# A change to a kernel

A Trainium2 kernel in Tile. Each change is traced through the code before it is run; then its result is given, and at the end why.

## The inputs

From the reference program:

~~~python
kernel_name = 'mk_decoder_preln_d1_seqx_r2_f0b5b6'
~~~

The reference program's inputs, by name, type and shape:

~~~text
x: float32 [2, 2048, 512]
ctx_1024: float32 [2, 77, 512]
L0_attn_W_q: float32 [512, 512]
L0_attn_W_k: float32 [512, 512]
L0_attn_W_v: float32 [512, 512]
L0_attn_W_o: float32 [512, 512]
L0_ffn_weights: float32 [512, 512]
L0_ffn_scale: float32 [512]
L0_ffn_bias: float32 [512]
~~~

## The kernel

This version passes the check below.

~~~python
import math
from contextlib import ExitStack
import concourse.bass as bass
import concourse.tile as tile
from concourse import mybir
from concourse.masks import make_identity
from concourse._compat import with_exitstack
F32 = mybir.dt.float32
AF = mybir.ActivationFunctionType
ALU = mybir.AluOpType
AX = mybir.AxisListType
P = 128
B, S, D = 2, 2048, 512
H, DK = 16, 32
C = 77
ND = D // P
BLK = 512
NB = S // BLK
CPB = BLK // P
NCH = S // P
SCALE = 1.0 / math.sqrt(DK)
EPS = 1e-5
MAX_VAL = 100.0
GELU_C = math.sqrt(2.0 / math.pi)
@with_exitstack
def decoder_layer(
    ctx: ExitStack,
    tc: tile.TileContext,
    x: bass.AP,
    ctx_kv: bass.AP,
    ctx_t: bass.AP,
    wq_t: bass.AP,
    wk_t: bass.AP,
    wv_t: bass.AP,
    wo_t: bass.AP,
    wf_t: bass.AP,
    f_scale: bass.AP,
    f_bias: bass.AP,
    rope_cos: bass.AP,
    rope_sin: bass.AP,
    out: bass.AP,
):
    nc = tc.nc
    const = ctx.enter_context(tc.tile_pool(name="const", bufs=1))
    kvq = ctx.enter_context(tc.tile_pool(name="kvq", bufs=1))
    xpool = ctx.enter_context(tc.tile_pool(name="xpool", bufs=2))
    espool = ctx.enter_context(tc.tile_pool(name="es", bufs=4))
    work = ctx.enter_context(tc.tile_pool(name="work", bufs=6))
    small = ctx.enter_context(tc.tile_pool(name="small", bufs=2))
    ps_sc = ctx.enter_context(tc.tile_pool(name="ps_sc", bufs=2, space=bass.MemoryType.PSUM))
    ps_acc = ctx.enter_context(tc.tile_pool(name="ps_acc", bufs=1, space=bass.MemoryType.PSUM))
    ps_m = ctx.enter_context(tc.tile_pool(name="ps_m", bufs=2, space=bass.MemoryType.PSUM))
    def load_x(b, blk):
        t = xpool.tile([P, CPB, D], F32, tag="x", name=f"x_{b}_{blk}")
        nc.sync.dma_start(
            t, x[b, blk * BLK : (blk + 1) * BLK, :].rearrange("(c p) d -> p c d", p=P)
        )
        return t
    def load_w(src, name):
        t = const.tile([P, ND, D], F32, tag=name, name=name)
        nc.sync.dma_start(t, src.rearrange("(i p) o -> p i o", p=P))
        return t
    x_first = load_x(0, 0)
    wq = load_w(wq_t, "wq")
    wk = load_w(wk_t, "wk")
    wv = load_w(wv_t, "wv")
    cos = const.tile([P, NCH, DK], F32, tag="cos", name="cos")
    sin = const.tile([P, NCH, DK], F32, tag="sin", name="sin")
    nc.sync.dma_start(cos, rope_cos.rearrange("(c p) d -> p c d", p=P))
    nc.sync.dma_start(sin, rope_sin.rearrange("(c p) d -> p c d", p=P))
    ident = const.tile([P, P], F32, tag="ident", name="ident")
    make_identity(nc, ident)
    ones = const.tile([P, P], F32, tag="ones", name="ones")
    nc.vector.memset(ones, 1.0)
    eps = const.tile([P, 1], F32, tag="eps", name="eps")
    nc.vector.memset(eps, EPS)
    negpads = []
    for i in range(2):
        t = const.tile([P, CPB, P], F32, tag=f"negpad{i}", name=f"negpad{i}")
        nc.gpsimd.memset(t, 0.0)
        negpads.append(t)
    late = {}
    def late_loads():
        late["wo"] = load_w(wo_t, "wo")
        wf = load_w(wf_t, "wf")
        nc.vector.tensor_scalar(wf, wf, 0.0, 2.0, ALU.is_ge, ALU.mult)
        nc.vector.tensor_scalar_add(wf, wf, -1.0)
        late["wf"] = wf
        for name, src in (("fs", f_scale), ("fb", f_bias)):
            t = const.tile([P, D], F32, tag=name, name=name)
            nc.sync.dma_start(t, src.to_broadcast([P, D]))
            late[name] = t
        for b in range(B):
            t = const.tile([C, D], F32, tag=f"ctx{b}", name=f"ctx{b}")
            nc.sync.dma_start(t, ctx_kv[b])
            tt = const.tile([P, ND, C], F32, tag=f"ctxT{b}", name=f"ctxT{b}")
            nc.sync.dma_start(tt, ctx_t[b].rearrange("(i p) c -> p i c", p=P))
            late["ctx", b] = t, tt
    def chunk_stats(xb, c, mv):
        st = small.tile([P, 6], F32, tag="st", name="st", bufs=4)
        nc.vector.bn_stats(st, xb[:, c, :])
        nc.vector.bn_aggr(mv[:, c, :], st)
    def block_rstd(mv):
        rstd = small.tile([P, CPB], F32, tag="rstd", name="rstd")
        nc.scalar.activation(rstd, mv[:, :, 1], AF.Sqrt, bias=eps)
        nc.vector.reciprocal(rstd, rstd)
        return rstd
    def normed_transposed(xb, c, mv, rstd, dst):
        xn = work.tile([P, D], F32, tag="w", name="xn")
        nc.vector.tensor_scalar(
            xn, xb[:, c, :], mv[:, c, 0:1], rstd[:, c : c + 1], ALU.subtract, ALU.mult
        )
        pt = ps_m.tile([P, ND, P], F32, tag="m", name="pt")
        for i in range(ND):
            nc.tensor.transpose(pt[:, i, :], xn[:, i * P : (i + 1) * P], ident)
        nc.scalar.copy(dst, pt)
    def project_batch(b, first):
        q_t, k_t, v_n = [], [], []
        held = None
        def transpose_qk(blk, c, qk):
            pt = ps_sc.tile([P, 2, ND, P], F32, tag="sc", name="ptqk")
            flat = qk.rearrange("p a d -> p (a d)")
            for a in range(2):
                for i in range(ND):
                    j = a * ND + i
                    nc.tensor.transpose(pt[:, a, i, :], flat[:, j * P : (j + 1) * P], ident)
            cols = slice(c * P, (c + 1) * P)
            nc.scalar.copy(q_t[blk][:, :, cols], pt[:, 0])
            nc.vector.tensor_copy(k_t[blk][:, :, cols], pt[:, 1])
        for blk in range(NB):
            xb = first if blk == 0 else nxt
            if blk + 1 < NB:
                nxt = load_x(b, blk + 1)
            q_t.append(kvq.tile([P, ND, BLK], F32, tag=f"q{blk}", name=f"q_{b}_{blk}"))
            k_t.append(kvq.tile([P, ND, BLK], F32, tag=f"k{blk}", name=f"k_{b}_{blk}"))
            mv = small.tile([P, CPB, 2], F32, tag="mv", name="mv")
            for c in range(CPB):
                chunk_stats(xb, c, mv)
            rstd = block_rstd(mv)
            for c in range(CPB):
                ch = blk * CPB + c
                xnt = work.tile([P, ND, P], F32, tag="w", name="xnt")
                normed_transposed(xb, c, mv, rstd, xnt)
                pqk = ps_sc.tile([P, 2, D], F32, tag="sc", name="pqk")
                for a, w in enumerate((wq, wk)):
                    for i in range(ND):
                        nc.tensor.matmul(
                            pqk[:, a, :], xnt[:, i, :], w[:, i, :], start=(i == 0), stop=(i == ND - 1)
                        )
                pv = ps_m.tile([P, D], F32, tag="m", name="pv")
                for i in range(ND):
                    nc.tensor.matmul(pv, xnt[:, i, :], wv[:, i, :], start=(i == 0), stop=(i == ND - 1))
                v = kvq.tile([P, D], F32, tag=f"v{ch}", name=f"v_{b}_{ch}")
                nc.scalar.copy(v, pv)
                v_n.append(v)
                heads = pqk.rearrange("p a (h d) -> p (a h) d", d=DK)
                pairs = pqk.rearrange("p a (h i t) -> p (a h) i t", i=DK // 2, t=2)
                t1 = espool.tile([P, 2, D], F32, tag="es", name="t1")
                t2 = espool.tile([P, 2, D], F32, tag="es", name="t2")
                t2p = t2.rearrange("p a (h i t) -> p (a h) i t", i=DK // 2, t=2)
                sinp = sin[:, ch, :].rearrange("p (i t) -> p i t", t=2)
                nc.vector.tensor_tensor(
                    t1.rearrange("p a (h d) -> p (a h) d", d=DK),
                    heads,
                    cos[:, ch, None, :].to_broadcast([P, 2 * H, DK]),
                    ALU.mult,
                )
                for t in range(2):
                    nc.vector.tensor_tensor(
                        t2p[:, :, :, t],
                        pairs[:, :, :, 1 - t],
                        sinp[:, None, :, t].to_broadcast([P, 2 * H, DK // 2]),
                        ALU.mult,
                    )
                nc.gpsimd.tensor_add(t1, t1, t2)
                if held is not None:
                    transpose_qk(*held)
                held = (blk, c, t1)
                background(1)
        transpose_qk(*held)
        return q_t, k_t, v_n
    def after_attention(b, blk, ot):
        wo, wf, fs, fb = late["wo"], late["wf"], late["fs"], late["fb"]
        ctxn, ctxt = late["ctx", b]
        xb = load_x(b, blk)
        yield
        mv = small.tile([P, CPB, 2], F32, tag="mv", name="mv2")
        for c in range(CPB):
            cols = slice(c * P, (c + 1) * P)
            po = ps_m.tile([P, D], F32, tag="m", name="po")
            for i in range(ND):
                nc.tensor.matmul(po, ot[:, i, cols], wo[:, i, :], start=(i == 0), stop=(i == ND - 1))
            nc.vector.tensor_add(xb[:, c, :], po, xb[:, c, :])
            chunk_stats(xb, c, mv)
            yield
        rstd = block_rstd(mv)
        yield
        for c in range(CPB):
            normed_transposed(xb, c, mv, rstd, ot[:, :, c * P : (c + 1) * P])
            yield
        ph = ps_m.tile([C, BLK], F32, tag="m", name="ph")
        for i in range(ND):
            nc.tensor.matmul(ph, ctxt[:, i, :], ot[:, i, :], start=(i == 0), stop=(i == ND - 1))
        h = work.tile([C, BLK], F32, tag="w", name="h")
        nc.vector.tensor_copy(h, ph)
        u = work.tile([C, BLK], F32, tag="w", name="u")
        nc.gpsimd.tensor_mul(u, h, h)
        nc.gpsimd.tensor_scalar(u, u, 0.044715, 1.0, ALU.mult, ALU.add)
        nc.gpsimd.tensor_mul(u, u, h)
        nc.scalar.activation(u, u, AF.Tanh, scale=GELU_C)
        nc.vector.tensor_scalar(u, u, 1.0, 0.5, ALU.add, ALU.mult)
        nc.gpsimd.tensor_mul(u, u, h)
        yield
        yield
        mv = small.tile([P, CPB, 2], F32, tag="mv", name="mv3")
        for c in range(CPB):
            px = ps_m.tile([P, D], F32, tag="m", name="px")
            nc.tensor.matmul(px, u[:, c * P : (c + 1) * P], ctxn, start=True, stop=True)
            nc.vector.tensor_add(xb[:, c, :], px, xb[:, c, :])
            chunk_stats(xb, c, mv)
            yield
        rstd = block_rstd(mv)
        yield
        for c in range(CPB):
            normed_transposed(xb, c, mv, rstd, ot[:, :, c * P : (c + 1) * P])
            yield
        for c in range(CPB):
            pf = ps_m.tile([P, D], F32, tag="m", name="pf")
            for i in range(ND):
                nc.tensor.matmul(
                    pf, ot[:, i, c * P : (c + 1) * P], wf[:, i, :], start=(i == 0), stop=(i == ND - 1)
                )
            y = work.tile([P, D], F32, tag="w", name="y")
            nc.vector.tensor_mul(y, pf, fs)
            nc.gpsimd.tensor_add(y, y, fb)
            nc.vector.tensor_scalar(y, y, -MAX_VAL, MAX_VAL, ALU.max, ALU.min)
            nc.gpsimd.tensor_add(xb[:, c, :], xb[:, c, :], y)
            r0 = blk * BLK + c * P
            nc.sync.dma_start(out[b, r0 : r0 + P, :], xb[:, c, :])
            yield
    queue = []
    def background(n):
        while queue and n > 0:
            if next(queue[0], queue) is queue:
                queue.pop(0)
            else:
                n -= 1
    def drain():
        while queue:
            background(1)
    def attend_batch(b, q_t, k_t, v_n):
        blocks = [(qb, g) for qb in range(NB) for g in range(ND)]
        state = {}
        def pass1_half(n, u, hp):
            qb, g = blocks[n]
            c, kb = divmod(u, NB)
            mx = state["mx", n]
            ps = ps_sc.tile([P, 2, BLK], F32, tag="sc", name="ps1")
            for j in range(2):
                r = slice((2 * hp + j) * DK, (2 * hp + j + 1) * DK)
                nc.tensor.matmul(
                    ps[:, j, :],
                    q_t[qb][r, g, c * P : (c + 1) * P],
                    k_t[kb][r, g, :],
                    start=True,
                    stop=True,
                )
            nc.vector.tensor_reduce(mx[:, c, 2 * hp : 2 * hp + 2, kb], ps, AX.X, ALU.max)
        def pass1_begin(n):
            state["mx", n] = small.tile([P, CPB, 4, NB], F32, tag="mx", name="mx")
        def pass1_end(n):
            mx = state.pop(("mx", n))
            pad = negpads[n % 2]
            nc.vector.tensor_reduce(
                pad.rearrange("p c (h z) -> p c h z", z=DK)[:, :, :, 0], mx, AX.X, ALU.max, negate=True
            )
            pt = ps_m.tile([P, CPB, P], F32, tag="m", name="ptm")
            for c in range(CPB):
                nc.tensor.transpose(pt[:, c, :], pad[:, c, :], ident)
            neg = small.tile([P, BLK], F32, tag="neg", name="neg")
            nc.vector.tensor_copy(neg, pt.rearrange("p c q -> p (c q)"))
            state["neg", n] = neg
        def pass2_half(n, kc, hp):
            qb, g = blocks[n]
            neg = state["neg", n]
            kb, c = divmod(kc, CPB)
            ps = ps_sc.tile([P, 2, BLK], F32, tag="sc", name="ps2")
            for j in range(2):
                r = slice((2 * hp + j) * DK, (2 * hp + j + 1) * DK)
                nc.tensor.matmul(
                    ps[:, j, :],
                    k_t[kb][r, g, c * P : (c + 1) * P],
                    q_t[qb][r, g, :],
                    start=True,
                    stop=False,
                )
            for j in range(2):
                r0 = (2 * hp + j) * DK
                nc.tensor.matmul(
                    ps[:, j, :], ones[r0 : r0 + 1, :], neg[r0 : r0 + 1, :], start=False, stop=True
                )
            es = espool.tile([P, 2, BLK], F32, tag="es", name="es")
            nc.scalar.activation(es, ps, AF.Exp, scale=SCALE)
            return es
        def weigh(n, kc, pair):
            qb, g = blocks[n]
            if kc == 0:
                state["acc"] = (
                    ps_acc.tile([P, BLK], F32, tag="num", name="num"),
                    ps_acc.tile([P, BLK], F32, tag="den", name="den"),
                )
            num, den = state["acc"]
            for dst, lhs in ((num, v_n[kc]), (den, None)):
                for h in range(4):
                    r = slice(h * DK, (h + 1) * DK)
                    w = ones[:, 0:DK] if lhs is None else lhs[:, g * P + h * DK : g * P + (h + 1) * DK]
                    nc.tensor.matmul(
                        dst[r, :], w, pair[h // 2][:, h % 2, :], start=(kc == 0), stop=(kc == NCH - 1)
                    )
            if kc == NCH - 1:
                finish(n, num, den)
        def finish(n, num, den):
            qb, g = blocks[n]
            nsb = work.tile([P, BLK], F32, tag="w", name="nsb")
            nc.scalar.copy(nsb, num)
            dsb = work.tile([P, BLK], F32, tag="w", name="dsb")
            nc.vector.tensor_copy(dsb, den)
            def piece(i):
                cols = slice(i * P, (i + 1) * P)
                nc.vector.reciprocal(dsb[:, cols], dsb[:, cols])
                nc.gpsimd.tensor_mul(q_t[qb][:, g, cols], nsb[:, cols], dsb[:, cols])
                if i == CPB - 1 and g == ND - 1:
                    queue.append(after_attention(b, qb, q_t[qb]))
            pieces.extend((piece, i) for i in range(CPB))
        pieces = []
        pending = None
        steps = [(n, kc) for n in range(len(blocks)) for kc in range(NCH)]
        pass1_begin(0)
        for u in range(NCH):
            pass1_half(0, u, 0)
            pass1_half(0, u, 1)
            background(1)
        pass1_end(0)
        early = NCH - 2
        for n, kc in steps:
            ahead = []
            if n + 1 < len(blocks):
                if kc == 0:
                    pass1_begin(n + 1)
                if kc < early:
                    ahead = [
                        (u, hp)
                        for u in range(kc * NCH // early, (kc + 1) * NCH // early)
                        for hp in range(2)
                    ]
                elif kc == early:
                    pass1_end(n + 1)
            half = len(ahead) // 2
            for u, hp in ahead[:half]:
                pass1_half(n + 1, u, hp)
            first = pass2_half(n, kc, 0)
            if pending is not None:
                weigh(*pending)
            for u, hp in ahead[half:]:
                pass1_half(n + 1, u, hp)
            pair = (first, pass2_half(n, kc, 1))
            pending = (n, kc, pair)
            if pieces:
                f, i = pieces.pop(0)
                f(i)
            elif kc % 2 == 0:
                background(1)
        weigh(*pending)
        while pieces:
            f, i = pieces.pop(0)
            f(i)
    for b in range(B):
        qkv = project_batch(b, x_first if b == 0 else x_next)
        if b == 0:
            late_loads()
        drain()
        attend_batch(b, *qkv)
        if b + 1 < B:
            x_next = load_x(b + 1, 0)
    drain()
def kernel(**inputs):
    import numpy as _np
    import concourse.bacc as _bacc
    import concourse.tile as _tile
    from concourse import mybir as _mybir
    from concourse.bass_utils import run_bass_kernel_spmd as _run
    f32 = _np.float32
    inv_freq = f32(1.0) / _np.power(f32(10000.0), _np.arange(0, DK, 2, dtype=f32) / f32(DK))
    angle = _np.arange(S, dtype=f32)[:, None] * inv_freq.astype(f32)
    sin = _np.sin(angle)
    def flipped(name):
        a = _np.asarray(inputs[name])
        return _np.swapaxes(a, -1, -2)
    given = {
        "x": inputs["x"],
        "ctx": inputs["ctx_1024"],
        "ctx_t": flipped("ctx_1024"),
        "wq_t": flipped("L0_attn_W_q"),
        "wk_t": flipped("L0_attn_W_k"),
        "wv_t": flipped("L0_attn_W_v"),
        "wo_t": flipped("L0_attn_W_o"),
        "wf_t": flipped("L0_ffn_weights"),
        "f_scale": _np.asarray(inputs["L0_ffn_scale"]).reshape(1, D),
        "f_bias": _np.asarray(inputs["L0_ffn_bias"]).reshape(1, D),
        "rope_cos": _np.repeat(_np.cos(angle), 2, axis=1),
        "rope_sin": _np.stack([-sin, sin], axis=-1).reshape(S, DK),
    }
    nc = _bacc.Bacc("TRN2", target_bir_lowering=False, num_devices=1)
    arrays, args = {}, []
    for name, a in given.items():
        a = _np.ascontiguousarray(a)
        arrays[f"in_{name}_dram"] = a
        args.append(
            nc.dram_tensor(f"in_{name}_dram", a.shape, _mybir.dt.from_np(a.dtype), kind="ExternalInput").ap()
        )
    args.append(nc.dram_tensor("out_0_dram", (B, S, D), F32, kind="ExternalOutput").ap())
    with _tile.TileContext(nc) as tc:
        decoder_layer(tc, *args)
    r = _run(nc, [arrays], core_ids=[0])
    return r.results[0]["out_0_dram"]
~~~

## The check

Each version is built for the chip and then run in the instruction-level simulator with its race detector on. The run must end, and the outputs must be finite and agree with the reference within bounds. A version can fail by a data race, a semaphore race, a deadlock, NaN or inf, wrong values, a read of memory that it has not written, or a refusal by the build. The simulator fills memory that was never written with NaN and refuses most reads of bytes that still belong to an earlier tile. Tile gives a tile its slot at its first write; tiles of one tag take their slots in the order in which the code first writes them, while other ready work may be reordered; a deadlock over slots is found when the kernel is built. The race detector takes semaphore waits and drains, with what follows from them, as order. Queue order serves between TensorE's matmuls and transposes, except in the row-tile case below; on another engine it does not order a compute instruction's write after an earlier compute instruction's read, whatever the distance. It also counts as data races, when nothing orders them, two engines on one PSUM bank and 32-partition quadrant, reads included; two matmuls from different row tiles of one tiling mode into one bank and quadrant; and two Pool instructions in which different Q7 cores both read or both write the same 16 partitions, the cores being counted from each operand's start partition. A wait on an engine's compute instruction covers its earlier compute instructions. Most reads of SBUF or PSUM bytes last written under another tensor's name are refused, padding included.

## Change 1, to the kernel above

~~~diff
--- before.py
+++ after.py
@@ -43,42 +43,33 @@
     nc = tc.nc
     const = ctx.enter_context(tc.tile_pool(name="const", bufs=1))
     kvq = ctx.enter_context(tc.tile_pool(name="kvq", bufs=1))
-    xpool = ctx.enter_context(tc.tile_pool(name="xpool", bufs=2))
-    espool = ctx.enter_context(tc.tile_pool(name="es", bufs=4))
-    work = ctx.enter_context(tc.tile_pool(name="work", bufs=6))
+    xpool = ctx.enter_context(tc.tile_pool(name="xpool", bufs=6))
+    spool = ctx.enter_context(tc.tile_pool(name="spool", bufs=5))
+    work = ctx.enter_context(tc.tile_pool(name="work", bufs=4))
     small = ctx.enter_context(tc.tile_pool(name="small", bufs=2))
-    ps_sc = ctx.enter_context(tc.tile_pool(name="ps_sc", bufs=2, space=bass.MemoryType.PSUM))
-    ps_acc = ctx.enter_context(tc.tile_pool(name="ps_acc", bufs=1, space=bass.MemoryType.PSUM))
-    ps_m = ctx.enter_context(tc.tile_pool(name="ps_m", bufs=2, space=bass.MemoryType.PSUM))
-    def load_x(b, blk):
-        t = xpool.tile([P, CPB, D], F32, tag="x", name=f"x_{b}_{blk}")
-        nc.sync.dma_start(
-            t, x[b, blk * BLK : (blk + 1) * BLK, :].rearrange("(c p) d -> p c d", p=P)
-        )
+    ps_s = ctx.enter_context(tc.tile_pool(name="ps_s", bufs=3, space=bass.MemoryType.PSUM))
+    ps_acc = ctx.enter_context(tc.tile_pool(name="ps_acc", bufs=2, space=bass.MemoryType.PSUM))
+    ps_m = ctx.enter_context(tc.tile_pool(name="ps_m", bufs=3, space=bass.MemoryType.PSUM))
+    def load_x(b, ch):
+        t = xpool.tile([P, D], F32, tag="x", name=f"x_{b}_{ch}")
+        nc.sync.dma_start(t, x[b, ch * P : (ch + 1) * P, :])
         return t
     def load_w(src, name):
         t = const.tile([P, ND, D], F32, tag=name, name=name)
         nc.sync.dma_start(t, src.rearrange("(i p) o -> p i o", p=P))
         return t
-    x_first = load_x(0, 0)
+    x_next = [load_x(0, 0), load_x(0, 1)]
     wq = load_w(wq_t, "wq")
     wk = load_w(wk_t, "wk")
     wv = load_w(wv_t, "wv")
-    cos = const.tile([P, NCH, DK], F32, tag="cos", name="cos")
-    sin = const.tile([P, NCH, DK], F32, tag="sin", name="sin")
+    cos = const.tile([P, NCH, DK // 2], F32, tag="cos", name="cos")
+    sin = const.tile([P, NCH, DK // 2], F32, tag="sin", name="sin")
     nc.sync.dma_start(cos, rope_cos.rearrange("(c p) d -> p c d", p=P))
     nc.sync.dma_start(sin, rope_sin.rearrange("(c p) d -> p c d", p=P))
     ident = const.tile([P, P], F32, tag="ident", name="ident")
     make_identity(nc, ident)
-    ones = const.tile([P, P], F32, tag="ones", name="ones")
-    nc.vector.memset(ones, 1.0)
     eps = const.tile([P, 1], F32, tag="eps", name="eps")
     nc.vector.memset(eps, EPS)
-    negpads = []
-    for i in range(2):
-        t = const.tile([P, CPB, P], F32, tag=f"negpad{i}", name=f"negpad{i}")
-        nc.gpsimd.memset(t, 0.0)
-        negpads.append(t)
     late = {}
     def late_loads():
         late["wo"] = load_w(wo_t, "wo")
@@ -90,113 +81,99 @@
             t = const.tile([P, D], F32, tag=name, name=name)
             nc.sync.dma_start(t, src.to_broadcast([P, D]))
             late[name] = t
-        for b in range(B):
-            t = const.tile([C, D], F32, tag=f"ctx{b}", name=f"ctx{b}")
-            nc.sync.dma_start(t, ctx_kv[b])
-            tt = const.tile([P, ND, C], F32, tag=f"ctxT{b}", name=f"ctxT{b}")
-            nc.sync.dma_start(tt, ctx_t[b].rearrange("(i p) c -> p i c", p=P))
-            late["ctx", b] = t, tt
-    def chunk_stats(xb, c, mv):
-        st = small.tile([P, 6], F32, tag="st", name="st", bufs=4)
-        nc.vector.bn_stats(st, xb[:, c, :])
-        nc.vector.bn_aggr(mv[:, c, :], st)
-    def block_rstd(mv):
-        rstd = small.tile([P, CPB], F32, tag="rstd", name="rstd")
-        nc.scalar.activation(rstd, mv[:, :, 1], AF.Sqrt, bias=eps)
+    def load_ctx(b):
+        t = const.tile([C, D], F32, tag="ctx", name=f"ctx_{b}")
+        nc.sync.dma_start(t, ctx_kv[b])
+        tt = const.tile([P, ND, C], F32, tag="ctxT", name=f"ctxT_{b}")
+        nc.sync.dma_start(tt, ctx_t[b].rearrange("(i p) c -> p i c", p=P))
+        late["ctx"] = t, tt
+    def chunk_stats(xc, mv):
+        st = small.tile([P, 6], F32, tag="st", name="st")
+        nc.vector.bn_stats(st, xc)
+        nc.vector.bn_aggr(mv, st)
+    def rstd_of(var, n):
+        rstd = small.tile([P, n], F32, tag=f"rstd{n}", name="rstd")
+        nc.scalar.activation(rstd, var, AF.Sqrt, bias=eps)
         nc.vector.reciprocal(rstd, rstd)
         return rstd
-    def normed_transposed(xb, c, mv, rstd, dst):
+    def normed_transposed(xc, mean, rstd, dst):
         xn = work.tile([P, D], F32, tag="w", name="xn")
-        nc.vector.tensor_scalar(
-            xn, xb[:, c, :], mv[:, c, 0:1], rstd[:, c : c + 1], ALU.subtract, ALU.mult
-        )
+        nc.vector.tensor_scalar(xn, xc, mean, rstd, ALU.subtract, ALU.mult)
         pt = ps_m.tile([P, ND, P], F32, tag="m", name="pt")
         for i in range(ND):
             nc.tensor.transpose(pt[:, i, :], xn[:, i * P : (i + 1) * P], ident)
         nc.scalar.copy(dst, pt)
-    def project_batch(b, first):
+    def project_batch(b, ahead):
         q_t, k_t, v_n = [], [], []
         held = None
-        def transpose_qk(blk, c, qk):
-            pt = ps_sc.tile([P, 2, ND, P], F32, tag="sc", name="ptqk")
-            flat = qk.rearrange("p a d -> p (a d)")
-            for a in range(2):
+        def transpose_qk(ch, qk):
+            blk, c = divmod(ch, CPB)
+            cols = slice(c * P, (c + 1) * P)
+            for a, (t, copy) in enumerate(((q_t, nc.scalar.copy), (k_t, nc.vector.tensor_copy))):
+                pt = ps_m.tile([P, ND, P], F32, tag="m", name="ptqk")
                 for i in range(ND):
-                    j = a * ND + i
-                    nc.tensor.transpose(pt[:, a, i, :], flat[:, j * P : (j + 1) * P], ident)
-            cols = slice(c * P, (c + 1) * P)
-            nc.scalar.copy(q_t[blk][:, :, cols], pt[:, 0])
-            nc.vector.tensor_copy(k_t[blk][:, :, cols], pt[:, 1])
-        for blk in range(NB):
-            xb = first if blk == 0 else nxt
-            if blk + 1 < NB:
-                nxt = load_x(b, blk + 1)
-            q_t.append(kvq.tile([P, ND, BLK], F32, tag=f"q{blk}", name=f"q_{b}_{blk}"))
-            k_t.append(kvq.tile([P, ND, BLK], F32, tag=f"k{blk}", name=f"k_{b}_{blk}"))
-            mv = small.tile([P, CPB, 2], F32, tag="mv", name="mv")
-            for c in range(CPB):
-                chunk_stats(xb, c, mv)
-            rstd = block_rstd(mv)
-            for c in range(CPB):
-                ch = blk * CPB + c
-                xnt = work.tile([P, ND, P], F32, tag="w", name="xnt")
-                normed_transposed(xb, c, mv, rstd, xnt)
-                pqk = ps_sc.tile([P, 2, D], F32, tag="sc", name="pqk")
-                for a, w in enumerate((wq, wk)):
-                    for i in range(ND):
-                        nc.tensor.matmul(
-                            pqk[:, a, :], xnt[:, i, :], w[:, i, :], start=(i == 0), stop=(i == ND - 1)
-                        )
-                pv = ps_m.tile([P, D], F32, tag="m", name="pv")
+                    nc.tensor.transpose(pt[:, i, :], qk[:, a, i * P : (i + 1) * P], ident)
+                copy(t[blk][:, :, cols], pt)
+        for ch in range(NCH):
+            xc = ahead.pop(0)
+            if ch + 2 < NCH:
+                ahead.append(load_x(b, ch + 2))
+            blk, c = divmod(ch, CPB)
+            if c == 0:
+                q_t.append(kvq.tile([P, ND, BLK], F32, tag=f"q{blk}", name=f"q_{b}_{blk}"))
+                k_t.append(kvq.tile([P, ND, BLK], F32, tag=f"k{blk}", name=f"k_{b}_{blk}"))
+            mv = small.tile([P, 2], F32, tag="mv1", name="mv")
+            chunk_stats(xc, mv)
+            rstd = rstd_of(mv[:, 1:2], 1)
+            xnt = work.tile([P, ND, P], F32, tag="w", name="xnt")
+            normed_transposed(xc, mv[:, 0:1], rstd, xnt)
+            pq = ps_s.tile([P, D], F32, tag="s", name="pq")
+            pk = ps_s.tile([P, D], F32, tag="s", name="pk")
+            pv = ps_s.tile([P, D], F32, tag="s", name="pv")
+            for dst, w in ((pq, wq), (pk, wk), (pv, wv)):
                 for i in range(ND):
-                    nc.tensor.matmul(pv, xnt[:, i, :], wv[:, i, :], start=(i == 0), stop=(i == ND - 1))
-                v = kvq.tile([P, D], F32, tag=f"v{ch}", name=f"v_{b}_{ch}")
-                nc.scalar.copy(v, pv)
-                v_n.append(v)
-                heads = pqk.rearrange("p a (h d) -> p (a h) d", d=DK)
-                pairs = pqk.rearrange("p a (h i t) -> p (a h) i t", i=DK // 2, t=2)
-                t1 = espool.tile([P, 2, D], F32, tag="es", name="t1")
-                t2 = espool.tile([P, 2, D], F32, tag="es", name="t2")
-                t2p = t2.rearrange("p a (h i t) -> p (a h) i t", i=DK // 2, t=2)
-                sinp = sin[:, ch, :].rearrange("p (i t) -> p i t", t=2)
-                nc.vector.tensor_tensor(
-                    t1.rearrange("p a (h d) -> p (a h) d", d=DK),
-                    heads,
-                    cos[:, ch, None, :].to_broadcast([P, 2 * H, DK]),
-                    ALU.mult,
+                    nc.tensor.matmul(dst, xnt[:, i, :], w[:, i, :], start=(i == 0), stop=(i == ND - 1))
+            v = kvq.tile([P, D], F32, tag=f"v{ch}", name=f"v_{b}_{ch}")
+            nc.scalar.copy(v, pv)
+            v_n.append(v)
+            r = spool.tile([P, 2, 2, D], F32, tag="s", name="r")
+            half = [P, H, DK // 2]
+            cs = cos[:, ch, None, :, None].to_broadcast(half + [2])
+            sn = sin[:, ch, None, :].to_broadcast(half)
+            for a, src in enumerate((pq, pk)):
+                pairs = src.rearrange("p (h i t) -> p h i t", i=DK // 2, t=2)
+                t1 = r[:, 0, a, :].rearrange("p (h i t) -> p h i t", i=DK // 2, t=2)
+                t2 = r[:, 1, a, :].rearrange("p (h i t) -> p h i t", i=DK // 2, t=2)
+                nc.vector.tensor_tensor(t1, pairs, cs, ALU.mult)
+                nc.vector.scalar_tensor_tensor(
+                    t2[:, :, :, 0], pairs[:, :, :, 1], -1.0, sn, ALU.mult, ALU.mult
                 )
-                for t in range(2):
-                    nc.vector.tensor_tensor(
-                        t2p[:, :, :, t],
-                        pairs[:, :, :, 1 - t],
-                        sinp[:, None, :, t].to_broadcast([P, 2 * H, DK // 2]),
-                        ALU.mult,
-                    )
-                nc.gpsimd.tensor_add(t1, t1, t2)
-                if held is not None:
-                    transpose_qk(*held)
-                held = (blk, c, t1)
-                background(1)
+                nc.vector.tensor_tensor(t2[:, :, :, 1], pairs[:, :, :, 0], sn, ALU.mult)
+            nc.gpsimd.tensor_add(r[:, 0], r[:, 0], r[:, 1])
+            if held is not None:
+                transpose_qk(*held)
+            held = (ch, r[:, 0])
+            background(1)
         transpose_qk(*held)
         return q_t, k_t, v_n
     def after_attention(b, blk, ot):
         wo, wf, fs, fb = late["wo"], late["wf"], late["fs"], late["fb"]
-        ctxn, ctxt = late["ctx", b]
-        xb = load_x(b, blk)
+        ctxn, ctxt = late["ctx"]
+        chunks = [slice(c * P, (c + 1) * P) for c in range(CPB)]
+        xs = [load_x(b, blk * CPB + c) for c in range(CPB)]
         yield
         mv = small.tile([P, CPB, 2], F32, tag="mv", name="mv2")
-        for c in range(CPB):
-            cols = slice(c * P, (c + 1) * P)
+        for c, cols in enumerate(chunks):
             po = ps_m.tile([P, D], F32, tag="m", name="po")
             for i in range(ND):
                 nc.tensor.matmul(po, ot[:, i, cols], wo[:, i, :], start=(i == 0), stop=(i == ND - 1))
-            nc.vector.tensor_add(xb[:, c, :], po, xb[:, c, :])
-            chunk_stats(xb, c, mv)
-            yield
-        rstd = block_rstd(mv)
+            nc.vector.tensor_add(xs[c], po, xs[c])
+            chunk_stats(xs[c], mv[:, c, :])
+            yield
+        rstd = rstd_of(mv[:, :, 1], CPB)
         yield
-        for c in range(CPB):
-            normed_transposed(xb, c, mv, rstd, ot[:, :, c * P : (c + 1) * P])
+        for c, cols in enumerate(chunks):
+            normed_transposed(xs[c], mv[:, c, 0:1], rstd[:, c : c + 1], ot[:, :, cols])
             yield
         ph = ps_m.tile([C, BLK], F32, tag="m", name="ph")
         for i in range(ND):
@@ -211,32 +188,29 @@
         nc.vector.tensor_scalar(u, u, 1.0, 0.5, ALU.add, ALU.mult)
         nc.gpsimd.tensor_mul(u, u, h)
         yield
+        mv = small.tile([P, CPB, 2], F32, tag="mv", name="mv3")
+        for c, cols in enumerate(chunks):
+            px = ps_m.tile([P, D], F32, tag="m", name="px")
+            nc.tensor.matmul(px, u[:, cols], ctxn, start=True, stop=True)
+            nc.vector.tensor_add(xs[c], px, xs[c])
+            chunk_stats(xs[c], mv[:, c, :])
+            yield
+        rstd = rstd_of(mv[:, :, 1], CPB)
         yield
-        mv = small.tile([P, CPB, 2], F32, tag="mv", name="mv3")
-        for c in range(CPB):
-            px = ps_m.tile([P, D], F32, tag="m", name="px")
-            nc.tensor.matmul(px, u[:, c * P : (c + 1) * P], ctxn, start=True, stop=True)
-            nc.vector.tensor_add(xb[:, c, :], px, xb[:, c, :])
-            chunk_stats(xb, c, mv)
-            yield
-        rstd = block_rstd(mv)
-        yield
-        for c in range(CPB):
-            normed_transposed(xb, c, mv, rstd, ot[:, :, c * P : (c + 1) * P])
-            yield
-        for c in range(CPB):
+        for c, cols in enumerate(chunks):
+            normed_transposed(xs[c], mv[:, c, 0:1], rstd[:, c : c + 1], ot[:, :, cols])
+            yield
+        for c, cols in enumerate(chunks):
             pf = ps_m.tile([P, D], F32, tag="m", name="pf")
             for i in range(ND):
-                nc.tensor.matmul(
-                    pf, ot[:, i, c * P : (c + 1) * P], wf[:, i, :], start=(i == 0), stop=(i == ND - 1)
-                )
+                nc.tensor.matmul(pf, ot[:, i, cols], wf[:, i, :], start=(i == 0), stop=(i == ND - 1))
             y = work.tile([P, D], F32, tag="w", name="y")
             nc.vector.tensor_mul(y, pf, fs)
             nc.gpsimd.tensor_add(y, y, fb)
             nc.vector.tensor_scalar(y, y, -MAX_VAL, MAX_VAL, ALU.max, ALU.min)
-            nc.gpsimd.tensor_add(xb[:, c, :], xb[:, c, :], y)
+            nc.gpsimd.tensor_add(xs[c], xs[c], y)
             r0 = blk * BLK + c * P
-            nc.sync.dma_start(out[b, r0 : r0 + P, :], xb[:, c, :])
+            nc.sync.dma_start(out[b, r0 : r0 + P, :], xs[c])
             yield
     queue = []
     def background(n):
@@ -249,139 +223,116 @@
         while queue:
             background(1)
     def attend_batch(b, q_t, k_t, v_n):
-        blocks = [(qb, g) for qb in range(NB) for g in range(ND)]
-        state = {}
-        def pass1_half(n, u, hp):
-            qb, g = blocks[n]
-            c, kb = divmod(u, NB)
-            mx = state["mx", n]
-            ps = ps_sc.tile([P, 2, BLK], F32, tag="sc", name="ps1")
-            for j in range(2):
-                r = slice((2 * hp + j) * DK, (2 * hp + j + 1) * DK)
-                nc.tensor.matmul(
-                    ps[:, j, :],
-                    q_t[qb][r, g, c * P : (c + 1) * P],
-                    k_t[kb][r, g, :],
-                    start=True,
-                    stop=True,
-                )
-            nc.vector.tensor_reduce(mx[:, c, 2 * hp : 2 * hp + 2, kb], ps, AX.X, ALU.max)
-        def pass1_begin(n):
-            state["mx", n] = small.tile([P, CPB, 4, NB], F32, tag="mx", name="mx")
-        def pass1_end(n):
-            mx = state.pop(("mx", n))
-            pad = negpads[n % 2]
-            nc.vector.tensor_reduce(
-                pad.rearrange("p c (h z) -> p c h z", z=DK)[:, :, :, 0], mx, AX.X, ALU.max, negate=True
-            )
-            pt = ps_m.tile([P, CPB, P], F32, tag="m", name="ptm")
-            for c in range(CPB):
-                nc.tensor.transpose(pt[:, c, :], pad[:, c, :], ident)
-            neg = small.tile([P, BLK], F32, tag="neg", name="neg")
-            nc.vector.tensor_copy(neg, pt.rearrange("p c q -> p (c q)"))
-            state["neg", n] = neg
-        def pass2_half(n, kc, hp):
-            qb, g = blocks[n]
-            neg = state["neg", n]
-            kb, c = divmod(kc, CPB)
-            ps = ps_sc.tile([P, 2, BLK], F32, tag="sc", name="ps2")
-            for j in range(2):
-                r = slice((2 * hp + j) * DK, (2 * hp + j + 1) * DK)
-                nc.tensor.matmul(
-                    ps[:, j, :],
-                    k_t[kb][r, g, c * P : (c + 1) * P],
-                    q_t[qb][r, g, :],
-                    start=True,
-                    stop=False,
-                )
-            for j in range(2):
-                r0 = (2 * hp + j) * DK
-                nc.tensor.matmul(
-                    ps[:, j, :], ones[r0 : r0 + 1, :], neg[r0 : r0 + 1, :], start=False, stop=True
-                )
-            es = espool.tile([P, 2, BLK], F32, tag="es", name="es")
-            nc.scalar.activation(es, ps, AF.Exp, scale=SCALE)
-            return es
-        def weigh(n, kc, pair):
-            qb, g = blocks[n]
-            if kc == 0:
-                state["acc"] = (
-                    ps_acc.tile([P, BLK], F32, tag="num", name="num"),
-                    ps_acc.tile([P, BLK], F32, tag="den", name="den"),
-                )
-            num, den = state["acc"]
-            for dst, lhs in ((num, v_n[kc]), (den, None)):
-                for h in range(4):
-                    r = slice(h * DK, (h + 1) * DK)
-                    w = ones[:, 0:DK] if lhs is None else lhs[:, g * P + h * DK : g * P + (h + 1) * DK]
+        pairs = [
+            (qb, g, c, hp) for qb in range(NB) for g in range(ND) for c in range(CPB) for hp in range(2)
+        ]
+        units = {}
+        class Pair:
+            def __init__(self, qb, g, c, hp):
+                self.qb, self.g, self.hp = qb, g, hp
+                self.cols = slice(c * P, (c + 1) * P)
+                self.rows = [slice((2 * hp + j) * DK, (2 * hp + j + 1) * DK) for j in range(2)]
+                if hp == 0:
+                    den = small.tile([P, 4], F32, tag="den", name="den", bufs=3)
+                    units[qb, g, c] = {"den": den}
+                self.unit = units[qb, g, c]
+                self.s = [spool.tile([P, S], F32, tag="s", name="sc") for _ in range(2)]
+                self.mx = small.tile([P, 2, NB], F32, tag="mx", name="mx")
+            def scores(self, kb):
+                keys = slice(kb * BLK, (kb + 1) * BLK)
+                for j, r in enumerate(self.rows):
+                    ps = ps_s.tile([P, BLK], F32, tag="s", name="ps")
                     nc.tensor.matmul(
-                        dst[r, :], w, pair[h // 2][:, h % 2, :], start=(kc == 0), stop=(kc == NCH - 1)
+                        ps, q_t[self.qb][r, self.g, self.cols], k_t[kb][r, self.g, :], start=True, stop=True
                     )
-            if kc == NCH - 1:
-                finish(n, num, den)
-        def finish(n, num, den):
-            qb, g = blocks[n]
-            nsb = work.tile([P, BLK], F32, tag="w", name="nsb")
-            nc.scalar.copy(nsb, num)
-            dsb = work.tile([P, BLK], F32, tag="w", name="dsb")
-            nc.vector.tensor_copy(dsb, den)
-            def piece(i):
-                cols = slice(i * P, (i + 1) * P)
-                nc.vector.reciprocal(dsb[:, cols], dsb[:, cols])
-                nc.gpsimd.tensor_mul(q_t[qb][:, g, cols], nsb[:, cols], dsb[:, cols])
-                if i == CPB - 1 and g == ND - 1:
-                    queue.append(after_attention(b, qb, q_t[qb]))
-            pieces.extend((piece, i) for i in range(CPB))
-        pieces = []
-        pending = None
-        steps = [(n, kc) for n in range(len(blocks)) for kc in range(NCH)]
-        pass1_begin(0)
-        for u in range(NCH):
-            pass1_half(0, u, 0)
-            pass1_half(0, u, 1)
+                    nc.vector.tensor_scalar(
+                        self.s[j][:, keys],
+                        ps,
+                        SCALE,
+                        None,
+                        ALU.mult,
+                        ALU.max,
+                        accum_out=self.mx[:, j, kb : kb + 1],
+                    )
+            def exps(self):
+                neg = small.tile([P, 2], F32, tag="neg", name="neg")
+                nc.vector.tensor_reduce(neg, self.mx, AX.X, ALU.max, negate=True)
+                den = self.unit["den"]
+                for j in range(2):
+                    h = 2 * self.hp + j
+                    nc.scalar.activation(
+                        self.s[j], self.s[j], AF.Exp, bias=neg[:, j : j + 1], accum_out=den[:, h : h + 1]
+                    )
+                if self.hp == 1:
+                    nc.vector.reciprocal(den, den)
+                    wide = small.tile([P, 4, DK], F32, tag="wide", name="wide", bufs=1)
+                    nc.gpsimd.tensor_copy(wide, den[:, :, None].to_broadcast([P, 4, DK]))
+                    self.unit["wide"] = wide
+            def turn(self, quarter):
+                keys = slice(quarter * BLK, (quarter + 1) * BLK)
+                for j, s in enumerate(self.s):
+                    pt = ps_m.tile([P, CPB, P], F32, tag="m", name="ptw")
+                    for i in range(CPB):
+                        k0 = quarter * BLK + i * P
+                        nc.tensor.transpose(pt[:, i, :], s[:, k0 : k0 + P], ident)
+                    copy = nc.scalar.copy if 2 * quarter + j < 5 else nc.vector.tensor_copy
+                    copy(s[:, keys], pt.rearrange("p c q -> p (c q)"))
+            def weigh(self, quarter):
+                if "acc" not in self.unit:
+                    self.unit["acc"] = ps_acc.tile([P, 2, P], F32, tag="acc", name="acc")
+                acc = self.unit["acc"]
+                for kc in range(quarter * CPB, (quarter + 1) * CPB):
+                    for j, r in enumerate(self.rows):
+                        d0 = self.g * P + r.start
+                        nc.tensor.matmul(
+                            acc[r, 0, :],
+                            v_n[kc][:, d0 : d0 + DK],
+                            self.s[j][:, kc * P : (kc + 1) * P],
+                            start=(kc == 0),
+                            stop=(kc == NCH - 1),
+                        )
+                if self.hp == 1 and quarter == NB - 1:
+                    self.finish(acc)
+            def finish(self, acc):
+                num = small.tile([P, P], F32, tag="num", name="num")
+                nc.scalar.copy(num, acc[:, 0, :])
+                wide = self.unit["wide"].rearrange("p h d -> p (h d)")
+                nc.tensor.transpose(acc[:, 1, :], wide, ident)
+                dst = q_t[self.qb]
+                nc.vector.tensor_mul(dst[:, self.g, self.cols], num, acc[:, 1, :])
+                if self.g == ND - 1 and self.cols.stop == BLK:
+                    queue.append(after_attention(b, self.qb, dst))
+        cur = Pair(*pairs[0])
+        for kb in range(NB):
+            cur.scores(kb)
+        cur.exps()
+        prev = None
+        for n in range(len(pairs)):
+            nxt = Pair(*pairs[n + 1]) if n + 1 < len(pairs) else None
+            for quarter, blocks in enumerate(((0, 1), (2,), (3,), ())):
+                if nxt is not None:
+                    for kb in blocks:
+                        nxt.scores(kb)
+                cur.turn(quarter)
+                if quarter == 0:
+                    if prev is not None:
+                        prev.weigh(NB - 1)
+                else:
+                    cur.weigh(quarter - 1)
+                if nxt is not None and quarter == 2:
+                    nxt.exps()
             background(1)
-        pass1_end(0)
-        early = NCH - 2
-        for n, kc in steps:
-            ahead = []
-            if n + 1 < len(blocks):
-                if kc == 0:
-                    pass1_begin(n + 1)
-                if kc < early:
-                    ahead = [
-                        (u, hp)
-                        for u in range(kc * NCH // early, (kc + 1) * NCH // early)
-                        for hp in range(2)
-                    ]
-                elif kc == early:
-                    pass1_end(n + 1)
-            half = len(ahead) // 2
-            for u, hp in ahead[:half]:
-                pass1_half(n + 1, u, hp)
-            first = pass2_half(n, kc, 0)
-            if pending is not None:
-                weigh(*pending)
-            for u, hp in ahead[half:]:
-                pass1_half(n + 1, u, hp)
-            pair = (first, pass2_half(n, kc, 1))
-            pending = (n, kc, pair)
-            if pieces:
-                f, i = pieces.pop(0)
-                f(i)
-            elif kc % 2 == 0:
-                background(1)
-        weigh(*pending)
-        while pieces:
-            f, i = pieces.pop(0)
-            f(i)
+            prev, cur = cur, nxt
+        prev.weigh(NB - 1)
     for b in range(B):
-        qkv = project_batch(b, x_first if b == 0 else x_next)
+        qkv = project_batch(b, x_next)
         if b == 0:
             late_loads()
         drain()
+        load_ctx(b)
         attend_batch(b, *qkv)
         if b + 1 < B:
-            x_next = load_x(b + 1, 0)
+            x_next = [load_x(b + 1, 0), load_x(b + 1, 1)]
     drain()
 def kernel(**inputs):
     import numpy as _np
@@ -392,7 +343,6 @@
     f32 = _np.float32
     inv_freq = f32(1.0) / _np.power(f32(10000.0), _np.arange(0, DK, 2, dtype=f32) / f32(DK))
     angle = _np.arange(S, dtype=f32)[:, None] * inv_freq.astype(f32)
-    sin = _np.sin(angle)
     def flipped(name):
         a = _np.asarray(inputs[name])
         return _np.swapaxes(a, -1, -2)
@@ -407,8 +357,8 @@
         "wf_t": flipped("L0_ffn_weights"),
         "f_scale": _np.asarray(inputs["L0_ffn_scale"]).reshape(1, D),
         "f_bias": _np.asarray(inputs["L0_ffn_bias"]).reshape(1, D),
-        "rope_cos": _np.repeat(_np.cos(angle), 2, axis=1),
-        "rope_sin": _np.stack([-sin, sin], axis=-1).reshape(S, DK),
+        "rope_cos": _np.cos(angle),
+        "rope_sin": _np.sin(angle),
     }
     nc = _bacc.Bacc("TRN2", target_bir_lowering=False, num_devices=1)
     arrays, args = {}, []
~~~

### Trace

1. Hunks in order.
- Pools: `xpool` 6 of [P, D]; new `spool` 5, tag "s"; `work` 4; PSUM `ps_s` 3, `ps_acc` 2, `ps_m` 3.
- Constants: half-width `cos`/`sin`; `ones`, `negpads` removed.
- `load_ctx`: single tags "ctx", "ctxT", reloaded per batch.
- Stats helpers take slices; `project_batch` works per chunk with `pq`, `pk`, `pv` (tag "s") and `r` [P,2,2,D].
- `after_attention`: four x tiles; one `yield` fewer.
- `attend_batch`: class `Pair`, scores in SBUF, transposed in place, `acc` [P,2,P].
- Host: plain cos and sin tables.

2. PSUM. Each tile is at most 2 KiB per partition (`acc` is 1 KiB, padded to one bank). 3+2+3 = 8 banks. Fits exactly.

3. SBUF per partition, in bytes.
- const: five weights 40960; cos, sin 2×1024; ident 512; eps 32; fs, fb 4096; ctx 2048; ctxT 1232, padded to about 1248. Sum 50944.
- kvq: q 32768, k 32768, v 16×2048 = 32768. Sum 98304.
- xpool 12288; spool 5×8192 = 40960; work 4×2048 = 8192.
- small: num 1024, wide 512, den 96, seven tiny tags 64 each = 448. Sum 2080.
- Total 212768, against about 208 KiB (224 KiB − 16 KiB; the Trainium skill, "SBUF — State Buffer"). The margin is narrow, less than 224 bytes with 32-byte padding per slot; with larger padding or further reserve it can overflow. A refusal is possible; the printed lines show a fit.

4. Rope. `t2[...,0] = pairs[...,1]·(−1)·sn`, `t2[...,1] = pairs[...,0]·sn`, the same signs as the old `[-sin, sin]` table. Each op has one PSUM input. `cs` is [P,H,16,2], three free dims; the `scalar_tensor_tensor` operands have two free dims. `r[:, 0]` and `r[:, 1]` are fully written before the add. `held` keeps one `r` alive, two of five slots. `pq`, `pk`, `pv` use all three "s" banks and release on VectorE and ScalarE reads that need no PSUM slot.

5. Do five `spool` slots suffice? At trip n, quarter 0, `nxt.scores(0)` writes `s[0]` and `s[1]` of pair n+1 while `cur` holds two and `prev` holds two until `prev.weigh(NB - 1)`. That is six tiles by code order. Slot five goes to `nxt.s[0]`; `nxt.s[1]` must wait for `prev`'s release. `prev.weigh(3)` needs `prev.turn(3)` from the earlier trip and the `acc` slot, already written at `weigh(0)`. It depends on nothing of `nxt`. Since ready work may be reordered, those matmuls go first and free two slots. The `ps` tiles waiting hold "s" banks only, which `weigh` does not need. Trip 0 has no `prev`: four tiles. The last trip has no `nxt`. No cycle forms, provided the reordering happens.

6. Other slot tags.
- `acc`: unit U is first written at `cur.weigh(0)` of hp 0 and released in `finish`, at quarter 0 of the trip of the next unit's hp 0; the next `acc` begins one quarter later. At most two.
- `wide` (1 slot): written in `exps` of (U, hp 1) during trip 2U; read in `finish` at trip 2U+2 quarter 0; the next write is at quarter 2 of that trip. In order.
- `den` 3, `mx` 2, `neg` 2: each released in `exps`.
- x: the last `after_attention` of batch 0 is queued at the final `weigh`; `x_next` takes two slots, its four loads take four. Six. `ahead.append(load_x(b, 2))` is written before `background(1)` starts the generator, so seven are wanted briefly; chunk 0 releases after `normed_transposed`, and the generator's loads merely wait. Later projection loads wait on slots while the generator's four are held, leaving two rotating slots; chunk ch needs no later chunk, so it advances.
- Generator length: 1+4+1+4+1+4+1+4+4 = 24 steps plus exhaustion, under 32 pairs per `qb`, so generators do not overlap.
- `work`: `u` lives across yields, with `xnt` and `xn` beside it; `h`, `u` plus two is four. Enough.
- "ctx": `drain()` precedes `load_ctx(1)`, so all batch-0 readers are traced; the generator reads `late["ctx"]` at its first step, which for batch 0 falls before that reload.

7. In-place turn. `turn(q)` reads columns q·512 to q·512+511 and writes the same columns with [key, query] blocks; `weigh` reads block kc as moving operand. `out[d, query] = v[key, d]ᵀ · s[key, query]`. Correct. `exps` precedes all turns. The scaled score's max feeds `neg`, so the bias matches; this relies on `accum_out` reducing with the second op `ALU.max`, whose definition is not printed.

8. Accumulation in `acc`. Head h writes partitions 32h to 32h+31, its own quadrant. The Trainium skill, "PSUM — Partial Sum Buffer", states that a first matmul clears written-bits for bank × written quadrants only, so the four groups are independent. The transpose into `acc[:, 1, :]` clears bits after all groups end; data stay, and `num` is already copied. `wide` transposed gives [(h d), query], matching `num`.

9. Writes to `q_t`. `finish` overwrites `dst[:, g, cols]` after both halves' scores read it; no later pair reads that region. `after_attention` is queued at the last unit of `qb`.

10. Bank conflicts. In `finish`, ScalarE reads `acc[:, 0, :]`, TensorE writes `acc[:, 1, :]`, VectorE reads it: different engines in one tile's bank, which Tile serializes; VectorE also waits on `num`. In `scores`, heads on row tiles 0/32 or 64/96 each get their own `ps` tile; two live tiles never share a bank. A reused slot is ordered through the VectorE read that released it. The `weigh` matmuls all contract over 128 rows, one row tile, different column tiles, as is the transpose. In `turn` one engine copies each `pt`. Splitting `ptqk` removes sharing.

11. Pool. `tensor_copy(wide, den…)` starts at partition 0 on both operands, like its neighbours; cores line up. The [C, BLK] ops are unchanged.

12. Unwritten reads. `den` has columns 0,1 from hp 0 and 2,3 from hp 1 before the reciprocal. `mx[:, j, kb]` is written for kb 0 to 3 (blocks (0,1),(2,),(3,)) before `nxt.exps()` at quarter 2. All 128 partitions of `acc[:, 0, :]` are written under the same tile.

13. Forecast. No certain fault appears. Possible ones: SBUF overflow at a narrow margin (step 3), refusal of the `accum_out` form with a `None` scalar, or a slot deadlock on `spool` (step 5). The riskiest access is the first write of `nxt.s[1]`, closed by `prev.weigh(NB - 1)` depending only on earlier work. The version is expected to pass.

Verdict before the run: it passes the check (chance of passing: 57 in 100).

### Result

The version deadlocked.

~~~text
DeadlockException: Deadlock detected!
Tile q_1_3_17140 (needed by I-17249, InstTensorCopy from kernel.py::116) is waiting for a slot of tag 'q3' of pool 'kvq' (bufs=1); all of that tag's slots are held by q_0_3_759.
Tile x_1_2_21308 (needed by I-21309, InstDMACopy from kernel.py::55) is waiting for a slot of tag 'x' of pool 'xpool' (bufs=6); all of that tag's slots are held by x_0_12_16428, x_0_13_16430, x_0_14_16432, x_0_15_16434, x_1_0_21304, x_1_1_21306.
Tile ptqk_17368 (needed by I-17369, InstMatmult from kernel.py::115) is waiting for a slot of tag 'm' of pool 'ps_m' (bufs=3); all of that tag's slots are held by ptqk_17244, ptqk_17303, ptqk_17362.
If the tiles on a line above must be live at the same time, raise bufs= for their tag or give some of them another tag.
  line 372, in kernel: with _tile.TileContext(nc) as tc:
~~~

## Trying a fix

The message's second-batch tile `q_1_3` waits for `q_0_3`, while three `ptqk` tiles hold all of tag "m". `after_attention(0, 3)` is queued by the closing `prev.weigh(NB - 1)` and steps once per chunk in `project_batch(1)`. `transpose_qk` for chunk 12, written in trip 13, follows only 13 of its 24 yields. Its q copy needs `q_0_3` released, but the rest of the generator still uses `ot` and needs later "m" tiles, behind the blocked `ptqk` tiles. Moving `ptqk` from the old "sc" tag to "m" set this off. `x_1_2_21308` belongs to `after_attention(1, 0)` and is stuck downstream. The repair must put all uses of `q_0_3` before that copy. Two steps per chunk do this, keeping the interleaving and the PSUM split.

~~~diff
--- before.py
+++ after.py
@@ -154,5 +154,5 @@
                 transpose_qk(*held)
             held = (ch, r[:, 0])
-            background(1)
+            background(2)
         transpose_qk(*held)
         return q_t, k_t, v_n
~~~

Twelve chunks now trace all 24 steps, before trip 13 writes the first copy into `q_1_3`, so its wait depends only on earlier code. Denser interleaving adds pressure on four "w" and six "x" slots, but `u` leaves three rotating and the four held x tiles leave two. No space total changes. The narrow SBUF margin, the `accum_out` form and races that the deadlock hid remain the main risks; a pass is more likely than not. Chance of passing: 75 in 100.

The patched version passed the check.

The run confirms that the slot deadlock is gone and shows no second fault; the patched version was not run on a chip. The patch cures the fault and keeps the change. It gives up the slower pacing: trips 12 to 15 of `project_batch(1)` have no generator step beside them. "The repair must put all uses" is too strong: taking `ptqk` off tag "m" would be another route, untested. A `drain()` before trip 12 would also put the generator's uses first.

## Why change 1 failed

The deciding rule is the check's: tiles of one tag are first written in the order in which the code writes them. Evacuations that wait for another tile's slot therefore must not, between them, hold every slot of a tag that the remaining users of that tile still need later in the code. One held bank of three would not block: here the q copies of chunks 12, 13 and 14 hold all three.

The passing kernel also stepped the generator once per chunk, but its `ptqk` sat in `ps_sc`, tag "sc", which the generator never uses.

On a chip. The build stops while the instructions are being ordered, so no program exists and nothing reaches a chip.

The trace in hindsight. No step followed the slots of tag "m" or tag `q3` across the batch boundary. Step 6 counted 24 steps correctly but compared them only with attention: "under 32 pairs per `qb`, so generators do not overlap". The last generator of batch 0 is paced by the 16 chunks of `project_batch`, which step 6 considered for `x`, `work` and "ctx" only. Its conclusion "chunk ch needs no later chunk, so it advances" looked at `x` slots alone.

Step 1 omitted the move of `ptqk` from `ps_sc` to `ps_m`, and step 10 judged it only for bank conflicts: "Splitting `ptqk` removes sharing." Setting `kvq` `bufs=1` beside `ot` being `q_t[self.qb]`, then listing the "m" tiles of trips 13 to 15, shows the cycle.

Step 13 ranked other risks, and its "No certain fault appears" is false. The sum of 212768 bytes recounts correctly. The patched version keeps the same pool sizes, the `accum_out` form, five `spool` slots and the place of `prev.weigh(NB - 1)`, and it passes, so none of the three risks that step 13 named was a fault. The reasoning of step 5 on `spool` holds.

To carry over. When a change moves a PSUM tile into a tag that a background generator also uses, count the generator's steps against the loop that paces it across the batch boundary. If a foreground copy waits for a single-slot tile that the generator still reads, list in code order the tiles of the shared tag that stay held behind that copy, and compare their number with the slots of the tag.
